# A change to a kernel

A Trainium2 kernel in raw Bass for eight cores. Each change is traced through the code before it is run; then its result is given, and at the end why.

## The inputs

From the reference program:

~~~python
kernel_name = 'mk_recurrent_d1_jaxref_2048_3e6a37'
~~~

The reference program's inputs, by name, type and shape, before any split over the cores:

~~~text
L0_attn_x: float32 [8, 2048, 2048]
L0_attn_Wq: float32 [2048, 4096]
L0_attn_Wk: float32 [2048, 1024]
L0_attn_Wv: float32 [2048, 512]
L0_attn_Wo: float32 [2048, 2048]
L0_attn_lq1: float32 [16, 128]
L0_attn_lq2: float32 [16, 128]
L0_attn_lk1: float32 [16, 128]
L0_attn_lk2: float32 [16, 128]
L0_attn_rms_w: float32 [128]
L0_ffn_w_up: float32 [4096, 2048]
L0_ffn_w_down: float32 [2048, 4096]
~~~

## The kernel

This version passes the check below. Parts that the changes do not touch are left out, as marked.

~~~python
import numpy as np
import ml_dtypes
import concourse.bass as bass
import concourse.mybir as mybir
from concourse.bass_utils import run_bass_kernel_spmd
from concourse.alu_op_type import AluOpType as AO
from contextlib import ExitStack
F32 = mybir.dt.float32
BF16 = mybir.dt.bfloat16
I8 = mybir.dt.int8
AF = mybir.ActivationFunctionType
AX = mybir.AxisListType.X
T = 2048
# ... lines 14 to 20 stand in the diff
NE = E // 128
NF2 = IFF // 128
NW_ELEM = float(E * IFF)
C0 = 1.0 / (127.0 ** 3 * 2048.0 * 64.0)
ISQ = float(1.0 / np.sqrt(128.0))
def _host_consts():
    th = 10000.0 ** (-np.arange(128, dtype=np.float64) / 128.0)
    ang = th[:, None] * np.arange(T, dtype=np.float64)[None, :]
    cos, sin = np.cos(ang), np.sin(ang)
    c_lo = np.concatenate([cos[0:64], cos[0:64]], 0).astype(np.float32)
    s_lo = np.concatenate([-sin[0:64], sin[0:64]], 0).astype(np.float32)
# ... lines 32 to 38 stand in the diff
    while v.max() > 0:
        par ^= (v & 1)
        v >>= 1
    h128 = np.where(par == 0, 1.0, -1.0)
    return {"c_lo": c_lo, "s_lo": s_lo, "c_hi": c_hi, "s_hi": s_hi, "tri": tri,
            "h128b": h128.astype(ml_dtypes.bfloat16),
# ... lines 45 to 51 stand in the diff
        b = h * 256
        cols += [b + 2 * j for j in range(64)] + [b + 2 * j + 1 for j in range(64)]
        cols += [b + 2 * j for j in range(64, 128)] + [b + 2 * j + 1 for j in range(64, 128)]
    return np.array(cols)
class Chain:
    def __init__(self, sem):
        self.sem, self.n = sem, 0
# ... lines 59 to 62 left out
def build_program():
# ... lines 64 to 69 left out
    wo = dt("wo", [E, E], F32, "ExternalInput")
    wupT = dt("wupT", [E, IFF], F32, "ExternalInput")
    wdnT = dt("wdnT", [IFF, E], F32, "ExternalInput")
    lqk = [dt(n, [128, 16], F32, "ExternalInput") for n in ("lq1", "lq2", "lk1", "lk2")]
# ... lines 74 to 87 stand in the diff
    qT_h = dt("qT_h", [128, H * 2 * T], BF16, "Internal")
    kT_h = dt("kT_h", [128, KVH * 2 * T], BF16, "Internal")
    v_h = dt("v_h", [128, KVH * T], BF16, "Internal")
    s_hbm = dt("s_hbm", [128, NE * T], BF16, "Internal")
    h2_h = dt("h2_h", [128, NF2 * T], F32, "Internal")
# ... lines 93 to 99 stand in the diff
        wsu_s = sbuf("wsu_s", [1, 1], F32)
        wsd_s = sbuf("wsd_s", [1, 1], F32)
# ... lines 102 to 115 stand in the diff
        _layernorm(nc, sem, dve, locals())
        _hadamard1(nc, sem, dve, locals())
        _project(nc, sem, dve, locals())
        with ExitStack() as pa:
            attT = pa.enter_context(nc.sbuf_tensor("attT", [128, H * T], BF16))
            _attention(nc, sem, dve, attT, locals())
            _wo(nc, sem, attT, locals())
# ... lines 123 to 128 left out
def _lambda(nc, sem, dve, g):
    loaded, mul, mm, ex, sub, rep = (sem("l_" + n) for n in
                                     ("ld", "mul", "mm", "ex", "sub", "rep"))
    with ExitStack() as ph:
        sb = lambda n, sh: ph.enter_context(nc.sbuf_tensor(n, sh, F32))
        pt = lambda n: ph.enter_context(nc.psum_tensor(n, [128, 512], F32))
        l = [sb(f"lam_l{i}", [128, 16]) for i in range(4)]
        row1, row2, lamrow = sb("row1", [1, 16]), sb("row2", [1, 16]), sb("lamrow", [1, 16])
        p0, p1, p2 = pt("p0"), pt("p1"), pt("p2")
        loads = [(g["tri_s"], g["trid"]), (g["h128b_s"], g["h128bd"]),
# ... lines 139 to 145 stand in the diff
                for d, s in loads:
                    e.dma_start(out=d[:, :], in_=s[:, :]).then_inc(loaded, 16)
            @blk.vector
            def _(e):
                e.wait_ge(loaded, 16 * len(loads))
                e.tensor_mul(l[0][:, :], l[0][:, :], l[2][:, :])
# ... lines 152 to 158 stand in the diff
                e.wait_ge(mul, 1)
                e.matmul(p0[0:1, 0:16], g["onc"][:, :], l[0][:, :], start=True, stop=True)
                e.matmul(p1[0:1, 0:16], g["onc"][:, :], l[1][:, :],
                         start=True, stop=True).then_inc(mm, 1)
                e.wait_ge(sub, 1)
                e.matmul(p2[:, 0:16], g["onr"][:, :], lamrow[:, :],
                         start=True, stop=True).then_inc(mm, 1)
            @blk.scalar
            def _(e):
                e.wait_ge(mm, 1)
# ... lines 169 to 175 stand in the diff
    wupT, wdnT = g["wupT"], g["wdnT"]
    tiles = [(wupT, r, c) for r in range(16) for c in range(2)] + \
            [(wdnT, r, 0) for r in range(32)]
    with ExitStack() as ph:
        sb = lambda n, sh: ph.enter_context(nc.sbuf_tensor(n, sh, F32))
        pt = lambda n: ph.enter_context(nc.psum_tensor(n, [128, 512], F32))
# ... lines 182 to 188 left out
        def load(e, par):
            for i in range(par, 64, 2):
# ... lines 191 to 193 left out
                e.dma_start(out=wst[par][:, :],
                            in_=w[r * 128:(r + 1) * 128,
                                  c * 2048:(c + 1) * 2048]).then_inc(ld[par], 16)
        with nc.Block() as blk:
            @blk.sync
            def _(e):
                load(e, 0)
            @blk.gpsimd
            def _(e):
                load(e, 1)
            @blk.vector
            def _(e):
# ... lines 206 to 210 left out
                for k in range(2):
                    e.reduce_sum(cols[k][:, :], acc[:, 32 * k:32 * k + 32],
                                 axis=AX).then_inc(col, 1)
                for k in range(2):
# ... lines 215 to 217 left out
                    e.reciprocal(rtmp[k][:, :], ws[k][:, :]).then_inc(rt, 1)
# ... lines 219 to 223 left out
            def _(e):
                for k in range(2):
                    e.wait_ge(col, k + 1)
                    e.matmul(pA[k][0:1, 0:1], g["onc"][:, :], cols[k][:, :],
                             start=True, stop=True).then_inc(mm, 1)
                for k in range(2):
                    e.wait_ge(rt, k + 1)
                    e.matmul(pC[k][:, 0:1], g["onr"][:, :], rtmp[k][:, :],
                             start=True, stop=True).then_inc(mm, 1)
            @blk.scalar
            def _(e):
                for k in range(2):
                    e.wait_ge(mm, 3 + k)
                    e.copy(out=rws[k][:, :], in_=pC[k][:, 0:1]).then_inc(rep, 1)
def _layernorm(nc, sem, dve, g):
    sq, vst, sr, xn, tp, cp = (sem("n_" + n) for n in ("sq", "var", "sd", "xn", "tp", "cp"))
    ld, sto = ([sem(f"n_{n}{i}") for i in range(2)] for n in ("ld", "st"))
    x, xnT_h = g["x"], g["xnT_h"]
    with ExitStack() as ph:
        sb = lambda n, sh, ty=F32: ph.enter_context(nc.sbuf_tensor(n, sh, ty))
        two = lambda n, sh, ty=F32: [sb(f"{n}{i}", sh, ty) for i in range(2)]
# ... lines 245 to 248 left out
        psT = [ph.enter_context(nc.psum_tensor(f"psT{i}", [128, 1024], BF16)) for i in range(4)]
        with nc.Block() as blk:
            @blk.sync
            def _(e):
                for t in range(16):
                    if t >= 2:
                        e.wait_ge(xn, t - 1)
                    e.dma_start(out=xt[t % 2][:, :],
                                in_=x[t * 128:(t + 1) * 128, :]).then_inc(ld[t % 2], 16)
            @blk.scalar
            def _(e):
                def copies(t):
# ... lines 261 to 263 left out
                    for f in range(16):
                        e.wait_ge(tp, 16 * t + f + 1)
                        e.copy(out=xstg[p][:, f * 128:(f + 1) * 128],
                               in_=psT[f % 4][:, 0:128]).then_inc(cp, 1)
# ... lines 268 to 299 left out
            def _(e):
                for t in range(16):
                    e.wait_ge(xn, t + 1)
                    for f in range(16):
                        n = 16 * t + f
                        if n >= 4:
                            e.wait_ge(cp, n - 3)
                        e.transpose(psT[f % 4][:, 0:128], xnbf[t % 2][:, f * 128:(f + 1) * 128],
                                    g["idn_s"][:, :]).then_inc(tp, 1)
            @blk.gpsimd
            def _(e):
                for t in range(16):
                    e.wait_ge(cp, 16 * (t + 1))
                    e.dma_start(out=xnT_h.rearrange("p (f t) -> p f t", f=16)[
                                    :, :, t * 128:(t + 1) * 128],
                                in_=xstg[t % 2][:, :].rearrange("p (f c) -> p f c", f=16)
                                ).then_inc(sto[t % 2], 16)
                for p in range(2):
                    e.wait_ge(sto[p], 16 * 8)
# ... lines 319 to 322 left out
        pairs = [(i, i | b) for i in range(nt) if not (i & b)]
# ... lines 324 to 348 left out
    mm, ev, bf, fold, tree, rep, qd = (
        sem("h_" + n) for n in ("mm", "ev", "bf", "fold", "tree", "rep", "q"))
# ... lines 351 to 354 left out
        sb = lambda n, sh, ty=F32: ph.enter_context(nc.sbuf_tensor(n, sh, ty))
# ... lines 356 to 412 left out
            def _(e):
                for tc in range(4):
                    if tc >= 2:
                        e.wait_ge(qd, tc - 1)
                    for f in range(16):
                        e.wait_ge(mm, 16 * tc + f + 1)
                        e.copy(out=W[(tc % 2) * 24 + f][:, :], in_=psH[f % 4][:, :]).then_inc(ev, 1)
# ... lines 420 to 453 left out
            def _(e):
                for tc in range(4):
                    e.wait_ge(qd, tc + 1)
                    for f in range(16):
                        e.dma_start(out=xq_h[:, f * T + tc * 512:f * T + (tc + 1) * 512],
                                    in_=qbf[tc % 2][:, f * 512:(f + 1) * 512]).then_inc(sto[tc % 2], 16)
                for b in range(2):
                    e.wait_ge(sto[b], 16 * 32)
def _project(nc, sem, dve, g):
# ... lines 463 to 468 left out
    qT_h, kT_h, v_h = g["qT_h"], g["kT_h"], g["v_h"]
    OTS = [("k", 0, 0), ("k", 0, 1), ("v", 0, 0)] + [("q", h, c) for h in range(4) for c in range(2)]
    with ExitStack() as ph:
        sb = lambda n, sh, ty=F32: ph.enter_context(nc.sbuf_tensor(n, sh, ty))
# ... lines 473 to 496 left out
        with nc.Block() as blk:
# ... lines 498 to 511 left out
            def _(e):
                def weights(gr):
# ... lines 514 to 526 left out
                    for o in range(8):
                        for ec in range(16):
                            col = gr * 1024 + o * 128
# ... lines 530 to 534 left out
                for gr, tc, kind, h, c, n, r in order():
# ... lines 536 to 544 left out
                    else:
                        e.wait_ge(rope, r + 1)
                        to, col = (kT_h, gr * 2 + c) if kind == "k" else (qT_h, (4 * gr + h) * 2 + c)
# ... lines 548 to 554 left out
            def _(e):
                nv = 0
                for gr, tc, kind, h, c, n, r in order():
                    p, xp = gr % 2, (gr * 4 + tc) % 2
                    if n % 44 == 0:
                        e.wait_ge(wl[p], 16 * 176 * (gr // 2 + 1))
                    if n % 11 == 0:
                        e.wait_ge(xl[xp], 16 * 16 * ((gr * 4 + tc) // 2 + 1))
                    if n >= 4:
                        e.wait_ge(ev, ev_total(n - 3))
                    w, col = {"k": (wkst[p], c * 2048), "v": (wvst[p], 0),
# ... lines 566 to 571 left out
                    if kind == "v":
                        e.wait_ge(ev, n + 1)
                        for i in range(4):
                            if nv >= 4:
                                e.wait_ge(vcp, nv - 3)
                            e.transpose(psV[i][:, 0:128], vbfb[:, i * 128:(i + 1) * 128],
                                        g["idn_s"][:, :]).then_inc(vtp, 1)
                            nv += 1
            @blk.scalar
            def _(e):
                nv = 0
                for gr, tc, kind, h, c, n, r in order():
                    e.wait_ge(mm, n + 1)
                    if kind == "v":
                        if nv:
                            e.wait_ge(vtp, nv)
                        e.copy(out=vbfb[:, :], in_=psP[n % 4][:, :]).then_inc(ev, 1)
                        for i in range(4):
# ... lines 590 to 592 left out
                            e.copy(out=vstg[i][:, :], in_=psV[i][:, 0:128]).then_inc(vcp, 1)
                            nv += 1
                    else:
# ... lines 596 to 600 left out
                        e.copy(out=Xs[b][64:128, :], in_=psP[n % 4][0:64, :]).then_inc(ev, 1)
            @blk.vector
            def _(e):
                e.wait_ge(tab, 16 * 4)
                for gr, tc, kind, h, c, n, r in order():
# ... lines 606 to 608 left out
                    sl = slice(tc * 512, (tc + 1) * 512)
                    e.wait_ge(ev, n + 1)
                    if r >= 3:
                        e.wait_ge(qst[b], 16 * (r // 3))
                    e.tensor_mul(m1b[b][:, :], Xc[b][:, :], ctab[c][:, sl])
# ... lines 614 to 869 stand in the diff
    sto = [sem(f"o_st{i}") for i in range(4)]
    wo, s_hbm = g["wo"], g["s_hbm"]
    with ExitStack() as ph:
        wost = [ph.enter_context(nc.sbuf_tensor(f"wost{i}", [128, 2048], BF16)) for i in range(3)]
        sstg = [ph.enter_context(nc.sbuf_tensor(f"sstg{i}", [128, 512], BF16)) for i in range(4)]
        psS = [ph.enter_context(nc.psum_tensor(f"psS{i}", [128, 512], F32)) for i in range(4)]
        with nc.Block() as blk:
# ... lines 877 to 911 left out
            def _(e):
                for n in range(64):
                    e.wait_ge(mm, n + 1)
                    if n >= 4:
                        e.wait_ge(sto[n % 4], 16 * (n // 4))
                    e.copy(out=sstg[n % 4][:, :], in_=psS[n % 4][:, :]).then_inc(ev, 1)
def _up(nc, sem, g):
# ... lines 919 to 922 left out
    with ExitStack() as ph:
        sb = lambda n, sh, ty=F32: ph.enter_context(nc.sbuf_tensor(n, sh, ty))
# ... lines 925 to 931 left out
        with nc.Block() as blk:
            @blk.sync
            def _(e):
                for f in range(16):
                    e.dma_start(out=xqs[:, f * T:(f + 1) * T],
                                in_=xq_h[:, f * T:(f + 1) * T]).then_inc(xl, 16)
                for o in range(NF2):
                    if o >= 3:
                        e.wait_ge(i8d, o - 2)
                    for ec in range(16):
                        e.dma_start(out=wstg[o % 3][:, ec * 128:(ec + 1) * 128],
                                    in_=wupT[ec * 128:(ec + 1) * 128, o * 128:(o + 1) * 128]
                                    ).then_inc(wl[o % 3], 16)
            @blk.scalar
            def _(e):
                def ternary(o):
# ... lines 948 to 950 left out
                    e.activation(i8sl[o % 3][:, :], wstg[o % 3][:, :], AF.Copy,
                                 scale=g["rwsu"][:, :]).then_inc(i8d, 1)
# ... lines 953 to 995 left out
            def _(e):
                for o in range(NF2):
                    for tc in range(4):
                        e.wait_ge(tt, 4 * o + tc + 1)
                        e.dma_start(out=h2_h[:, o * T + tc * 512:o * T + (tc + 1) * 512],
                                    in_=h2b[tc][:, :]).then_inc(sto[tc], 16)
                for tc in range(4):
                    e.wait_ge(sto[tc], 16 * 32)
def _hadamard2(nc, sem, dve, K2, g):
    ld, mm, ev, bf, fold, tree, rep, qd = (sem("g_" + n) for n in
                                           ("ld", "mm", "ev", "bf", "fold", "tree", "rep", "q"))
    h2_h, mrow1, betar, combo = g["h2_h"], g["mrow1"], g["betar"], g["combo"]
    with ExitStack() as ph:
        sb = lambda n, sh, ty=F32: ph.enter_context(nc.sbuf_tensor(n, sh, ty))
# ... lines 1010 to 1048 left out
            def _(e):
                for n in range(8 * NF2):
                    e.wait_ge(mm, n + 1)
                    e.copy(out=W[n % NF2][:, :], in_=psH[n % 4][:, 0:256]).then_inc(ev, 1)
# ... lines 1053 to 1088 left out
def _down(nc, sem, K2, g):
    brm, brc, wl, i8d, cl, mm, us, gs, sgd, tp, xa = (
        sem("d_" + n) for n in ("brm", "brc", "wl", "i8", "cl", "mm", "us", "gs", "sg", "tp",
                                "xa"))
    sl_, xl, sto = ([sem(f"d_{n}{i}") for i in range(2)] for n in ("sl", "xl", "st"))
    wdnT, s_hbm, x, out, betar = g["wdnT"], g["s_hbm"], g["x"], g["out"], g["betar"]
    with ExitStack() as ph:
        sb = lambda n, sh, ty=F32: ph.enter_context(nc.sbuf_tensor(n, sh, ty))
# ... lines 1097 to 1107 left out
        with nc.Block() as blk:
            @blk.sync
            def _(e):
                for o in range(16):
                    if o:
                        e.wait_ge(i8d, o)
                    for ec in range(32):
                        e.dma_start(out=wst2[:, ec * 128:(ec + 1) * 128],
                                    in_=wdnT[ec * 128:(ec + 1) * 128, o * 128:(o + 1) * 128]
                                    ).then_inc(wl, 16)
# ... lines 1118 to 1124 left out
                def turn(n):
                    b = n % 2
                    e.wait_ge(sgd, n + 1)
                    for i in range(4):
                        k = 4 * n + i
                        if k >= 3:
                            e.wait_ge(xa, k - 2)
                        e.transpose(psX[k % 3][:, 0:128], sgb[b][:, i * 128:(i + 1) * 128],
                                    g["idn_s"][:, :]).then_inc(tp, 1)
# ... lines 1134 to 1148 left out
            def _(e):
                def ternary(o):
# ... lines 1151 to 1153 left out
                    e.activation(i8s2[:, :], wst2[:, :], AF.Copy,
                                 scale=g["rwsd"][:, :]).then_inc(i8d, 1)
                for tc in range(4):
                    e.wait_ge(brm, tc + 1)
                    e.copy(out=brep[:, tc * 512:(tc + 1) * 512], in_=psB[:, :]).then_inc(brc, 1)
# ... lines 1159 to 1167 left out
            def _(e):
                def clip(o):
# ... lines 1170 to 1172 left out
                    e.tensor_scalar(tsl2[o % 2][:, :], i8s2[:, :], 1.0, -1.0,
                                    AO.min, AO.max).then_inc(cl, 1)
                def add_x(n):
# ... lines 1176 to 1179 left out
                    for i in range(4):
                        k = 4 * n + i
                        e.wait_ge(tp, k + 1)
# ... lines 1183 to 1186 left out
                for o in range(16):
                    if o + 1 < 16:
                        clip(o + 1)
                    for tc in range(4):
# ... lines 1191 to 1201 left out
                        if n >= 2:
                            e.wait_ge(tp, 4 * (n - 1))
# ... lines 1204 to 1231 left out
def _prep_inputs(L0_attn_x, L0_attn_Wq, L0_attn_Wk, L0_attn_Wv, L0_attn_Wo,
                 L0_attn_lq1, L0_attn_lq2, L0_attn_lk1, L0_attn_lk2,
                 L0_attn_rms_w, L0_ffn_w_up, L0_ffn_w_down):
    cons = _host_consts()
# ... lines 1236 to 1242 left out
    base = {
# ... lines 1244 to 1247 left out
        "lk2": np.ascontiguousarray(np.asarray(L0_attn_lk2, dtype=f32).T),
        "rmsw": np.ascontiguousarray(np.asarray(L0_attn_rms_w, dtype=f32).reshape(128, 1)),
        "c_lo": cons["c_lo"], "s_lo": cons["s_lo"],
        "c_hi": cons["c_hi"], "s_hi": cons["s_hi"],
# ... lines 1252 to 1258 stand in the diff
    for b in range(8):
        m = dict(base)
        m["x"] = np.ascontiguousarray(xs[b])
        in_maps.append(m)
# ... lines 1263 to 1272 left out
~~~

## The check

Each version is built for the chip and then run in the instruction-level simulator with its race detector on. The run must end, and the outputs must be finite and agree with the reference within bounds. A version can fail by a data race, a semaphore race, a deadlock, NaN or inf, wrong values, a read of memory that it has not written, or a refusal by the build. The simulator fills memory that was never written with NaN and refuses most reads of bytes that still belong to an earlier tile. The race detector takes semaphore waits and drains, with what follows from them, as order. Queue order serves between TensorE's matmuls and transposes, except in the row-tile case below; on another engine it does not order a compute instruction's write after an earlier compute instruction's read, whatever the distance. It also counts as data races, when nothing orders them, two engines on one PSUM bank and 32-partition quadrant, reads included; two matmuls from different row tiles of one tiling mode into one bank and quadrant; and two Pool instructions in which different Q7 cores both read or both write the same 16 partitions, the cores being counted from each operand's start partition. A wait on an engine's compute instruction covers its earlier compute instructions. Most reads of SBUF or PSUM bytes last written under another tensor's name are refused, padding included.

## Change 1, to the kernel above

~~~diff
--- before.py
+++ after.py
@@ -14,7 +14,7 @@
 E = 2048
 H = 16
 KVH = 4
-NEG = -1e30
+NEG = -1e34
 LAM = 0.8 - 0.6 * float(np.exp(-0.3 * 0))
 CR = 1.0 - LAM
 IFF = 4096
@@ -32,7 +32,7 @@
     c_hi = np.concatenate([cos[64:128], cos[64:128]], 0).astype(np.float32)
     s_hi = np.concatenate([-sin[64:128], sin[64:128]], 0).astype(np.float32)
     tri = np.where(np.arange(128)[None, :] > np.arange(128)[:, None],
-                   np.float32(NEG), np.float32(0.0)).astype(np.float32)
+                   NEG, 0.0).astype(ml_dtypes.bfloat16)
     ii, jj = np.meshgrid(np.arange(128), np.arange(128), indexing="ij")
     v = (ii & jj).astype(np.int64)
     par = np.zeros((128, 128), dtype=np.int64)
@@ -45,7 +45,9 @@
             "h128f": h128.astype(np.float32),
             "idn": np.eye(128).astype(ml_dtypes.bfloat16),
             "ones_r": np.ones((1, 128), dtype=np.float32),
-            "ones_c": np.ones((128, 1), dtype=np.float32)}
+            "ones_c": np.ones((128, 1), dtype=np.float32),
+            "ones": np.ones((128, 128), dtype=np.float32),
+            "epsidn": (128.0 * 1e-8 * np.eye(128)).astype(np.float32)}
 def _perm_cols(nheads):
     cols = []
     for h in range(nheads):
@@ -74,14 +76,15 @@
     rmswd = dt("rmsw", [128, 1], F32, "ExternalInput")
     cd = [dt("c_lo", [128, T], F32, "ExternalInput"), dt("c_hi", [128, T], F32, "ExternalInput")]
     sd = [dt("s_lo", [128, T], F32, "ExternalInput"), dt("s_hi", [128, T], F32, "ExternalInput")]
-    trid = dt("trid", [128, 128], F32, "ExternalInput")
+    trid = dt("trid", [128, 128], BF16, "ExternalInput")
     h128bd = dt("h128bd", [128, 128], BF16, "ExternalInput")
     h128fd = dt("h128fd", [128, 128], F32, "ExternalInput")
     idnd = dt("idnd", [128, 128], BF16, "ExternalInput")
     ones_rd = dt("ones_rd", [1, 128], F32, "ExternalInput")
     ones_cd = dt("ones_cd", [128, 1], F32, "ExternalInput")
     eps1d = dt("eps1d", [128, 1], F32, "ExternalInput")
-    eps2d = dt("eps2d", [128, 1], F32, "ExternalInput")
+    onesd = dt("onesd", [128, 128], F32, "ExternalInput")
+    epsidnd = dt("epsidnd", [128, 128], F32, "ExternalInput")
     out = dt("out", [T, E], F32, "ExternalOutput")
     xnT_h = dt("xnT_h", [128, NE * T], BF16, "Internal")
     xq_h = dt("xq_h", [128, NE * T], BF16, "Internal")
@@ -93,7 +96,7 @@
     with ExitStack() as st:
         sbuf = lambda n, sh, ty: st.enter_context(nc.sbuf_tensor(n, sh, ty))
         sem = lambda n: st.enter_context(nc.semaphore(n))
-        lamrep = sbuf("lamrep", [128, 16], F32)
+        neglam = sbuf("neglam", [128, 16], F32)
         rms_s = sbuf("rms_s", [128, 1], F32)
         rwsu = sbuf("rwsu", [128, 1], F32)
         rwsd = sbuf("rwsd", [128, 1], F32)
@@ -102,14 +105,15 @@
         combo = sbuf("combo", [1, 1], F32)
         mrow1 = sbuf("mrow1", [1, T], F32)
         betar = sbuf("betar", [1, T], F32)
-        tri_s = sbuf("tri_s", [128, 128], F32)
+        tri_s = sbuf("tri_s", [128, 128], BF16)
         h128b_s = sbuf("h128b_s", [128, 128], BF16)
         h128f_s = sbuf("h128f_s", [128, 128], F32)
         idn_s = sbuf("idn_s", [128, 128], BF16)
         onr = sbuf("onr", [1, 128], F32)
         onc = sbuf("onc", [128, 1], F32)
         eps1_s = sbuf("eps1_s", [128, 1], F32)
-        eps2_s = sbuf("eps2_s", [128, 1], F32)
+        ones_s = sbuf("ones_s", [128, 128], F32)
+        epsidn_s = sbuf("epsidn_s", [128, 128], F32)
         dve = Chain(sem("dve_own"))
         _lambda(nc, sem, dve, locals())
         _weight_means(nc, sem, dve, locals())
@@ -139,7 +143,7 @@
                  (g["h128f_s"], g["h128fd"]), (g["idn_s"], g["idnd"]),
                  (g["onr"], g["ones_rd"]), (g["onc"], g["ones_cd"]),
                  (g["rms_s"], g["rmswd"]), (g["eps1_s"], g["eps1d"]),
-                 (g["eps2_s"], g["eps2d"])] + list(zip(l, g["lqk"]))
+                 (g["ones_s"], g["onesd"]), (g["epsidn_s"], g["epsidnd"])] + list(zip(l, g["lqk"]))
         with nc.Block() as blk:
             @blk.sync
             def _(e):
@@ -152,7 +156,8 @@
                 e.tensor_mul(l[1][:, :], l[1][:, :], l[3][:, :]).then_inc(mul, 1)
                 e.wait_ge(ex, 1)
                 dve(e, e.tensor_sub(lamrow[:, :], row1[:, :], row2[:, :]))
-                e.tensor_scalar_add(lamrow[:, :], lamrow[:, :], float(LAM)).then_inc(sub, 1)
+                e.tensor_scalar(lamrow[:, :], lamrow[:, :], float(LAM), -1.0, AO.add,
+                                AO.mult).then_inc(sub, 1)
             @blk.tensor
             def _(e):
                 e.wait_ge(loaded, 16 * len(loads))
@@ -169,7 +174,7 @@
                 e.activation(row1[:, :], p0[0:1, 0:16], AF.Exp)
                 e.activation(row2[:, :], p1[0:1, 0:16], AF.Exp).then_inc(ex, 1)
                 e.wait_ge(mm, 2)
-                e.copy(out=g["lamrep"][:, :], in_=p2[:, 0:16]).then_inc(rep, 1)
+                e.copy(out=g["neglam"][:, :], in_=p2[:, 0:16]).then_inc(rep, 1)
 def _weight_means(nc, sem, dve, g):
     ld = [sem("w_ld0"), sem("w_ld1")]
     red, col, mm, rt, rep = (sem("w_" + n) for n in ("red", "col", "mm", "rt", "rep"))
@@ -614,256 +619,241 @@
                     dve(e, e.tensor_mul(Xs[b][:, :], Xs[b][:, :], stab[c][:, sl]))
                     e.tensor_add(qkst[b][:, :], m1b[b][:, :], Xs[b][:, :]).then_inc(rope, 1)
 def _attention(nc, sem, dve, attT, g):
-    ptd, msd, tad = (sem("a_" + n) for n in ("ptd", "msd", "tad"))
     kvl, ql = ([sem(f"a_{n}{i}") for i in range(2)] for n in ("kvl", "ql"))
-    emm, tpp, att, row, rpm = (sem("a_" + n) for n in ("emm", "tpp", "att", "row", "rpm"))
-    tri, dif, pn, evv, zer, ats, tau = (sem("a_" + n) for n in
-                                        ("tri", "dif", "pn", "evv", "zer", "ats", "tau"))
-    exs, exp2, evs, sqs, msc, tsq = (sem("a_" + n) for n in
-                                     ("exs", "exp2", "evs", "sqs", "msc", "tsq"))
+    en, ex = ([sem(f"a_{n}{c}") for c in range(2)] for n in ("en", "ex"))
+    dg, dif, ysd, dzd, tp, tv = (sem("a_" + n) for n in ("dg", "dif", "ysd", "dzd", "tp", "tv"))
+    av, ar, sqd, ss, lnd, rsd, atd = (sem("a_" + n) for n in
+                                      ("av", "ar", "sq", "ss", "ln", "rs", "at"))
     kT_h, qT_h, v_h, tri_s, idn_s = g["kT_h"], g["qT_h"], g["v_h"], g["tri_s"], g["idn_s"]
-    onr, onc = g["onr"], g["onc"]
+    NT, NM, SK = 256, 64, 2
     with ExitStack() as ph:
-        sb = lambda n, sh, ty=F32, **kw: ph.enter_context(nc.sbuf_tensor(n, sh, ty, **kw))
+        sb = lambda n, sh, ty=F32: ph.enter_context(nc.sbuf_tensor(n, sh, ty))
+        pt = lambda n, sh, ty=F32: ph.enter_context(nc.psum_tensor(n, sh, ty))
         kg = [sb(f"kg{i}", [128, 2 * T], BF16) for i in range(2)]
         vg = [sb(f"vg{i}", [128, T], BF16) for i in range(2)]
         qh = [sb(f"qh{i}", [128, 2 * T], BF16) for i in range(2)]
-        e0b, e1b = sb("e0b", [128, 2 * T], BF16), sb("e1b", [128, 2 * T], BF16)
-        Pf, Pb = sb("Pf", [128, T], BF16), sb("Pb", [128, 8 * T], BF16)
-        PT = sb("PT", [128, 16 * 512], BF16, is_transpose_dest=True)
-        A0, A1 = sb("A0", [128, 8]), sb("A1", [128, 8])
-        S0, S1, SZ, r0, lr1, r2 = (sb(n, [128, 2]) for n in ("S0", "S1", "SZ", "r0", "lr1", "r2"))
-        sqb, msb, taub = sb("sqb", [128, 512]), sb("msb", [128, 512]), sb("taub", [128, 512])
-        msrow, taurow = sb("msrow", [1, 512]), sb("taurow", [1, 1024])
-        pt = lambda n, sh, ty=F32: ph.enter_context(nc.psum_tensor(n, sh, ty))
-        psE0 = [pt(f"psE0{i}", [128, 512]) for i in range(2)]
-        psE1 = [pt(f"psE1{i}", [128, 512]) for i in range(2)]
-        psT4 = [pt(f"psT4{i}", [128, 1024], BF16) for i in range(2)]
-        psAt, psRo = pt("psAt", [128, 512]), pt("psRo", [128, 512])
-        pairs, odd, even, c0 = {}, {}, {}, [0, 0, 0]
-        for m in range(64):
-            for qs in range(4):
-                qt = 4 * (m % 4) + qs
-                pairs[m, qs], odd[m, qs], even[m, qs] = c0
-                c0 = [c0[0] + qt // 4 + 1, c0[1] + (qt + 1) // 2, c0[2] + (qt + 2) // 2]
-            pairs[m, 4], odd[m, 4], even[m, 4] = c0
-        n_sc = lambda k: k // 2
-        n_ve = lambda k: (k + 1) // 2
-        def evacuated(e, k):
-            if n_sc(k):
-                e.wait_ge(evs, n_sc(k))
-            if n_ve(k):
-                e.wait_ge(evv, n_ve(k))
-        def width(qt, kc):
-            return 512 if kc < qt // 4 else (qt % 4 + 1) * 128
-        def evac_list(m, qs):
-            qt = 4 * (m % 4) + qs
-            return [(kt, odd[m, qs] + i) for i, kt in enumerate(range(1, qt + 1, 2))]
+        eb = [[sb(f"eb{c}{i}", [128, T], BF16) for i in range(3)] for c in range(2)]
+        P = [sb(f"P{i}", [128, T], BF16) for i in range(2)]
+        PT = [sb(f"PT{i}", [128, 16, 512], BF16) for i in range(2)]
+        Za, Zs, R, cf, Z2 = sb("Za", [128, 16]), sb("Zs", [128, 8]), sb("R", [128, 8]), \
+            sb("cf", [128, 4]), sb("Z2", [128, 4])
+        dz = [sb(f"dz{i}", [128, 512]) for i in range(2)]
+        araw = [sb(f"araw{i}", [128, 512]) for i in range(2)]
+        sqb = [sb(f"sqb{i}", [128, 512]) for i in range(2)]
+        lnb = sb("lnb", [128, 512])
+        rsb = [sb(f"rsb{i}", [128, 512]) for i in range(2)]
+        psE = [pt(f"psE{c}", [128, 1024]) for c in range(2)]
+        psT = [pt(f"psT{i}", [128, 8, 128], BF16) for i in range(2)]
+        psAt, psSS = pt("psAt", [128, 512]), pt("psSS", [128, 512])
+        pieces, first = [], [0]
+        for t in range(NT):
+            qt = t % 16
+            pieces.append([(b, min(8, qt + 1 - b)) for b in range(0, qt + 1, 8)])
+            first.append(first[-1] + len(pieces[t]))
         with nc.Block() as blk:
             @blk.sync
             def _(e):
-                for m in range(64):
-                    h, qc = m // 4, m % 4
+                for h in range(16):
                     gr = h // 4
-                    if m % 16 == 0:
+                    if h % 4 == 0:
                         if gr >= 2:
-                            e.wait_ge(att, 16 * (gr - 1))
+                            e.wait_ge(av, 16 * (gr - 1))
                         p = gr % 2
-                        e.dma_start(out=kg[p][:, 0:T],
-                                    in_=kT_h[:, 2 * gr * T:(2 * gr + 1) * T]).then_inc(kvl[p], 16)
-                        e.dma_start(out=kg[p][:, T:2 * T],
-                                    in_=kT_h[:, (2 * gr + 1) * T:(2 * gr + 2) * T]).then_inc(kvl[p], 16)
+                        e.dma_start(out=kg[p][:, :],
+                                    in_=kT_h[:, 2 * gr * T:(2 * gr + 2) * T]).then_inc(kvl[p], 16)
                         e.dma_start(out=vg[p][:, :],
                                     in_=v_h[:, gr * T:(gr + 1) * T]).then_inc(kvl[p], 16)
-                    if qc == 0:
-                        if h >= 2:
-                            e.wait_ge(emm, pairs[4 * (h - 1), 0])
+                    if h >= 2:
+                        e.wait_ge(en[1], first[16 * (h - 1)])
+                    e.dma_start(out=qh[h % 2][:, :],
+                                in_=qT_h[:, 2 * h * T:(2 * h + 2) * T]).then_inc(ql[h % 2], 16)
+            @blk.tensor
+            def _(e):
+                def energies(t):
+                    h, qt = t // 16, t % 16
+                    kp, qp = kg[(h // 4) % 2], qh[h % 2]
+                    if qt == 0:
+                        e.wait_ge(ql[h % 2], 16 * (h // 2 + 1))
+                    if t % 64 == 0:
+                        e.wait_ge(kvl[(h // 4) % 2], 32 * (h // 8 + 1))
+                    for i, (b, nb) in enumerate(pieces[t]):
+                        n = first[t] + i
                         for c in range(2):
-                            e.dma_start(out=qh[h % 2][:, c * T:(c + 1) * T],
-                                        in_=qT_h[:, (2 * h + c) * T:(2 * h + c + 1) * T]
-                                        ).then_inc(ql[h % 2], 16)
-                    for qs in range(4):
-                        qt = 4 * qc + qs
-                        sl = (qc % 2) * 4 + qs
-                        e.wait_ge(pn, 4 * m + qs + 1)
+                            if n:
+                                e.wait_ge(ex[c], n)
+                            for b4 in range(0, nb, 4):
+                                k = min(4, nb - b4)
+                                col = c * T + (b + b4) * 128
+                                diag = b + b4 + k == qt + 1
+                                op = e.matmul(psE[c][:, b4 * 128:(b4 + k) * 128],
+                                              qp[:, c * T + qt * 128:c * T + (qt + 1) * 128],
+                                              kp[:, col:col + k * 128], start=True, stop=not diag)
+                                if diag:
+                                    op = e.matmul(psE[c][:, (b4 + k - 1) * 128:(b4 + k) * 128],
+                                                  idn_s[:, :], tri_s[:, :], start=False, stop=True)
+                            op.then_inc(en[c], 1)
+                def turn(t):
+                    for i, (b, nb) in enumerate(pieces[t]):
+                        n = first[t] + i
+                        e.wait_ge(ysd, t + 1)
+                        if n >= 2:
+                            e.wait_ge(tv, n - 1)
+                        for j in range(nb):
+                            op = e.transpose(psT[n % 2][:, j, :],
+                                             P[t % 2][:, (b + j) * 128:(b + j + 1) * 128],
+                                             idn_s[:, :])
+                        op.then_inc(tp, 1)
+                def values(m, part):
+                    gr, nk = m // 16, 4 * (m % 4) + 4
+                    lo, hi = nk * part // 3, nk * (part + 1) // 3
+                    if part == 0:
+                        e.wait_ge(tv, first[4 * m + 4])
                         if m:
-                            e.wait_ge(att, m)
-                        for kt in range(0, qt + 1, 2):
-                            e.dma_start_transpose(
-                                PT[:, kt * 512 + qs * 128:kt * 512 + (qs + 1) * 128],
-                                Pb[:, sl * T + kt * 128:sl * T + (kt + 1) * 128]).then_inc(ptd, 16)
-                    e.wait_ge(msc, m + 1)
-                    e.dma_start(out=msb[m:m + 1, :], in_=msrow[0:1, :]).then_inc(msd, 16)
-                e.wait_ge(msd, 16 * 64)
-                for s in range(32):
-                    e.wait_ge(tau, 1)
-                    if s:
-                        e.wait_ge(rpm, 2 * s)
-                    e.dma_start(out=taurow[0:1, :].rearrange("p (r c) -> p r c", r=2),
-                                in_=taub[2 * s:2 * s + 2, :]).then_inc(tad, 16)
-            @blk.tensor
-            def _(e):
-                for m in range(64):
+                            e.wait_ge(ar, m)
+                    for kt in range(lo, hi):
+                        q0 = max(0, kt - (nk - 4)) * 128
+                        op = e.matmul(psAt[:, q0:512], vg[gr % 2][:, kt * 128:(kt + 1) * 128],
+                                      PT[m % 2][:, kt, q0:512], start=(kt == 0), stop=(kt == nk - 1))
+                    if part == 2:
+                        op.then_inc(av, 1)
+                def sumsq(m):
+                    e.wait_ge(sqd, m + 1)
+                    e.wait_ge(dzd, 4 * (m + 1))
+                    if m:
+                        e.wait_ge(lnd, m)
+                    e.matmul(psSS[:, :], g["ones_s"][:, :], sqb[m % 2][:, :], start=True, stop=False)
+                    e.matmul(psSS[:, :], g["ones_s"][:, :], dz[m % 2][:, :],
+                             start=False, stop=True).then_inc(ss, 1)
+                energies(0)
+                for s in range(NT + 12):
+                    if s >= 3 and s - 3 < NT:
+                        turn(s - 3)
+                    m, part = divmod(s - 7, 4)
+                    if 0 <= m < NM:
+                        if part < 3:
+                            values(m, part)
+                        else:
+                            sumsq(m)
+                    if s + 1 < NT:
+                        energies(s + 1)
+            @blk.scalar
+            def _(e):
+                def first_exp(t):
+                    for i, (b, nb) in enumerate(pieces[t]):
+                        n = first[t] + i
+                        for c in range(2):
+                            e.wait_ge(en[c], n + 1)
+                            a = (t % 4) * 4 + 2 * i + c
+                            e.activation(eb[c][t % 3][:, b * 128:(b + nb) * 128],
+                                         psE[c][:, 0:nb * 128], AF.Exp, scale=ISQ,
+                                         accum_out=Za[:, a:a + 1]).then_inc(ex[c], 1)
+                def second_exp(t):
+                    ks, r = (t % 16 + 1) * 128, t % 4
+                    e.wait_ge(dif, t + 1)
+                    if t >= 2:
+                        e.wait_ge(tp, first[t - 1])
+                    if t >= 4:
+                        e.wait_ge(dzd, t - 3)
+                    e.activation(P[t % 2][:, 0:ks], eb[0][t % 3][:, 0:ks], AF.Exp,
+                                 scale=R[:, 2 * r:2 * r + 1],
+                                 accum_out=Z2[:, r:r + 1]).then_inc(ysd, 1)
+                def inv_rms(m):
+                    e.wait_ge(ss, m + 1)
+                    e.activation(lnb[:, :], psSS[:, :], AF.Ln,
+                                 scale=1.0 / (128.0 * CR * CR)).then_inc(lnd, 1)
+                    if m >= 2:
+                        e.wait_ge(atd, m - 1)
+                    e.wait_ge(lnd, m + 1)
+                    e.activation(rsb[m % 2][:, :], lnb[:, :], AF.Exp,
+                                 scale=-0.5).then_inc(rsd, 1)
+                for s in range(NT + 12):
+                    if s < NT:
+                        first_exp(s)
+                    if s >= SK and s - SK < NT:
+                        second_exp(s - SK)
+                    m, part = divmod(s - 11, 4)
+                    if part == 0 and 0 <= m < NM:
+                        inv_rms(m)
+            @blk.vector
+            def _(e):
+                def combine(t):
+                    h, ks, r, sl = t // 16, (t % 16 + 1) * 128, t % 4, t % 3
+                    one, two, four = slice(r, r + 1), slice(2 * r, 2 * r + 2), 4 * r
+                    e0, e1 = eb[0][sl], eb[1][sl]
+                    e.wait_ge(ex[0], first[t + 1])
+                    e.wait_ge(ex[1], first[t + 1])
+                    z = Za[:, four:four + 2]
+                    if len(pieces[t]) == 2:
+                        dve(e, e.tensor_add(Zs[:, two], z, Za[:, four + 2:four + 4]))
+                        z = Zs[:, two]
+                    dve(e, e.reciprocal(R[:, two], z))
+                    dve(e, e.scalar_tensor_tensor(cf[:, one], R[:, 2 * r + 1:2 * r + 2],
+                                                  g["neglam"][:, h:h + 1], z[:, 0:1],
+                                                  AO.mult, AO.mult))
+                    dve(e, e.tensor_scalar(e1[:, 0:ks], e1[:, 0:ks], cf[:, one], None, AO.mult))
+                    e.wait_ge(dg, t + 1)
+                    e.tensor_add(e0[:, 0:ks], e0[:, 0:ks], e1[:, 0:ks]).then_inc(dif, 1)
+                def evacuate(t):
+                    m, q = t // 4, t % 4
+                    for i, (b, nb) in enumerate(pieces[t]):
+                        n = first[t] + i
+                        e.wait_ge(tp, n + 1)
+                        if m >= 2:
+                            e.wait_ge(av, m - 1)
+                        e.tensor_copy(PT[m % 2][:, b:b + nb, q * 128:(q + 1) * 128],
+                                      psT[n % 2][:, 0:nb, :]).then_inc(tv, 1)
+                def raw(m):
+                    e.wait_ge(av, m + 1)
+                    if m >= 2:
+                        e.wait_ge(sqd, m - 1)
+                    e.tensor_copy(araw[m % 2][:, :], psAt[:, :]).then_inc(ar, 1)
+                def normed(m):
                     h, qc = m // 4, m % 4
-                    gr = h // 4
-                    kp, qp = kg[gr % 2], qh[h % 2]
-                    if qc == 0:
-                        e.wait_ge(ql[h % 2], 32 * (h // 2 + 1))
-                    if m % 16 == 0:
-                        e.wait_ge(kvl[gr % 2], 48 * (gr // 2 + 1))
-                    for qs in range(4):
-                        qt = 4 * qc + qs
-                        for kc in range(qt // 4 + 1):
-                            n = pairs[m, qs] + kc
-                            cw = width(qt, kc)
-                            if n >= 2:
-                                e.wait_ge(exs, n - 1)
-                            e.matmul(psE0[n % 2][:, 0:cw], qp[:, qt * 128:(qt + 1) * 128],
-                                     kp[:, kc * 512:kc * 512 + cw], start=True, stop=True)
-                            e.matmul(psE1[n % 2][:, 0:cw], qp[:, T + qt * 128:T + (qt + 1) * 128],
-                                     kp[:, T + kc * 512:T + kc * 512 + cw],
-                                     start=True, stop=True).then_inc(emm, 1)
-                        sl = (qc % 2) * 4 + qs
-                        e.wait_ge(pn, 4 * m + qs + 1)
-                        for kt, k in evac_list(m, qs):
-                            if k >= 2:
-                                evacuated(e, k - 1)
-                            e.transpose(psT4[k % 2][:, 0:128],
-                                        Pb[:, sl * T + kt * 128:sl * T + (kt + 1) * 128],
-                                        idn_s[:, :]).then_inc(tpp, 1)
-                    e.wait_ge(ptd, 16 * even[m, 4])
-                    evacuated(e, odd[m, 4])
-                    e.wait_ge(zer, m + 1)
-                    if m:
-                        e.wait_ge(ats, m)
-                    for kt in range(4 * qc + 4):
-                        op = e.matmul(psAt[:, :], vg[gr % 2][:, kt * 128:(kt + 1) * 128],
-                                      PT[:, kt * 512:(kt + 1) * 512],
-                                      start=(kt == 0), stop=(kt == 4 * qc + 3))
-                    op.then_inc(att, 1)
-                    e.wait_ge(sqs, m + 1)
-                    if m:
-                        e.wait_ge(msc, m)
-                    e.matmul(psRo[0:1, :], onc[:, :], sqb[:, :], start=True,
-                             stop=True).then_inc(row, 1)
-                for r in range(64):
-                    if r % 2 == 0:
-                        e.wait_ge(tad, 16 * (r // 2 + 1))
-                    if r == 0:
-                        e.wait_ge(msc, 64)
-                    else:
-                        e.wait_ge(ats, 64 + r)
-                    e.matmul(psRo[:, :], onr[:, :], taurow[0:1, (r % 2) * 512:(r % 2 + 1) * 512],
-                             start=True, stop=True).then_inc(rpm, 1)
-            @blk.scalar
-            def _(e):
-                for m in range(64):
-                    qc = m % 4
-                    for qs in range(4):
-                        qt = 4 * qc + qs
-                        q = 4 * m + qs
-                        par = qt % 2
-                        if q >= 2:
-                            e.wait_ge(pn, q - 1)
-                        for kc in range(qt // 4 + 1):
-                            n = pairs[m, qs] + kc
-                            cw = width(qt, kc)
-                            if kc == qt // 4:
-                                e.wait_ge(tri, q + 1)
-                            else:
-                                e.wait_ge(emm, n + 1)
-                            o = par * T + kc * 512
-                            e.activation(e0b[:, o:o + cw], psE0[n % 2][:, 0:cw], AF.Exp, scale=ISQ,
-                                         accum_out=A0[:, par * 4 + kc:par * 4 + kc + 1])
-                            e.activation(e1b[:, o:o + cw], psE1[n % 2][:, 0:cw], AF.Exp, scale=ISQ,
-                                         accum_out=A1[:, par * 4 + kc:par * 4 + kc + 1]
-                                         ).then_inc(exs, 1)
-                        e.wait_ge(dif, q + 1)
-                        if q:
-                            e.wait_ge(pn, q)
-                        ks = (qt + 1) * 128
-                        e.activation(Pf[:, 0:ks], e0b[:, par * T:par * T + ks], AF.Exp,
-                                     accum_out=SZ[:, par:par + 1]).then_inc(exp2, 1)
-                        for kt, k in evac_list(m, qs):
-                            if k % 2 == 0:
-                                continue
-                            e.wait_ge(tpp, k + 1)
-                            if m:
-                                e.wait_ge(att, m)
-                            e.copy(out=PT[:, kt * 512 + qs * 128:kt * 512 + (qs + 1) * 128],
-                                   in_=psT4[k % 2][:, 0:128]).then_inc(evs, 1)
-                    e.wait_ge(att, m + 1)
-                    if m:
-                        e.wait_ge(row, m)
-                    e.activation(sqb[:, :], psAt[:, :], AF.Square).then_inc(sqs, 1)
-                    e.wait_ge(row, m + 1)
-                    if m:
-                        e.wait_ge(msd, 16 * m)
-                    e.copy(out=msrow[0:1, :], in_=psRo[0:1, :]).then_inc(msc, 1)
-                e.wait_ge(msd, 16 * 64)
-                e.activation(taub[0:64, :], msb[0:64, :], AF.Sqrt, scale=1.0 / (128.0 * CR * CR),
-                             bias=g["eps2_s"][0:64, :]).then_inc(tsq, 1)
-            @blk.vector
-            def _(e):
-                for m in range(64):
-                    h, qc = m // 4, m % 4
-                    for qs in range(4):
-                        qt = 4 * qc + qs
-                        q = 4 * m + qs
-                        par = qt % 2
-                        n = pairs[m, qs] + qt // 4
-                        cw = width(qt, qt // 4)
-                        one = slice(par, par + 1)
-                        e.wait_ge(emm, n + 1)
-                        e.tensor_add(psE0[n % 2][:, cw - 128:cw], psE0[n % 2][:, cw - 128:cw],
-                                     tri_s[:, :])
-                        e.tensor_add(psE1[n % 2][:, cw - 128:cw], psE1[n % 2][:, cw - 128:cw],
-                                     tri_s[:, :]).then_inc(tri, 1)
-                        nch = qt // 4 + 1
-                        e.wait_ge(exs, n + 1)
-                        e.reduce_sum(S0[:, one], A0[:, par * 4:par * 4 + nch], axis=AX)
-                        dve(e, e.reduce_sum(S1[:, one], A1[:, par * 4:par * 4 + nch], axis=AX))
-                        e.reciprocal(r0[:, one], S0[:, one])
-                        dve(e, e.reciprocal(lr1[:, one], S1[:, one]))
-                        dve(e, e.tensor_mul(lr1[:, one], lr1[:, one], g["lamrep"][:, h:h + 1]))
-                        sl = slice(par * T, par * T + (qt + 1) * 128)
-                        e.tensor_scalar(e1b[:, sl], e1b[:, sl], lr1[:, one], None, AO.mult)
-                        dve(e, e.tensor_scalar(e0b[:, sl], e0b[:, sl], r0[:, one], None, AO.mult))
-                        dve(e, e.tensor_sub(e0b[:, sl], e0b[:, sl], e1b[:, sl]))
-                        dg = slice(par * T + qt * 128, par * T + (qt + 1) * 128)
-                        e.tensor_add(e0b[:, dg], e0b[:, dg], tri_s[:, :]).then_inc(dif, 1)
-                        e.wait_ge(exp2, q + 1)
-                        dve(e, e.reciprocal(r2[:, one], SZ[:, one]))
-                        if m >= 2:
-                            e.wait_ge(att, m - 1)
-                        pb = ((qc % 2) * 4 + qs) * T
-                        e.tensor_scalar(Pb[:, pb:pb + (qt + 1) * 128], Pf[:, 0:(qt + 1) * 128],
-                                        r2[:, one], None, AO.mult).then_inc(pn, 1)
-                        for kt, k in evac_list(m, qs):
-                            if k % 2 == 1:
-                                continue
-                            e.wait_ge(tpp, k + 1)
-                            if m:
-                                e.wait_ge(att, m)
-                            e.tensor_copy(PT[:, kt * 512 + qs * 128:kt * 512 + (qs + 1) * 128],
-                                          psT4[k % 2][:, 0:128]).then_inc(evv, 1)
-                    zb = [(kt, qs) for kt in range(4 * qc + 4) for qs in range(4) if 4 * qc + qs < kt]
-                    if m:
-                        e.wait_ge(att, m)
-                    for kt, qs in zb:
-                        op = e.memset(PT[:, kt * 512 + qs * 128:kt * 512 + (qs + 1) * 128], 0.0)
-                    op.then_inc(zer, 1)
-                    e.wait_ge(sqs, m + 1)
-                    e.tensor_scalar(attT[:, h * T + qc * 512:h * T + (qc + 1) * 512], psAt[:, :],
-                                    g["rms_s"][:, :], None, AO.mult).then_inc(ats, 1)
-                e.wait_ge(tsq, 1)
-                e.reciprocal(taub[0:64, :], taub[0:64, :]).then_inc(tau, 1)
-                e.wait_ge(ats, 64)
-                for r in range(64):
-                    h, qc = r // 4, r % 4
-                    sl = slice(h * T + qc * 512, h * T + (qc + 1) * 512)
-                    e.wait_ge(rpm, r + 1)
-                    e.tensor_mul(attT[:, sl], attT[:, sl], psRo[:, :]).then_inc(ats, 1)
+                    e.wait_ge(rsd, m + 1)
+                    e.wait_ge(ar, m + 1)
+                    e.scalar_tensor_tensor(attT[:, h * T + qc * 512:h * T + (qc + 1) * 512],
+                                           araw[m % 2][:, :], g["rms_s"][:, :], rsb[m % 2][:, :],
+                                           AO.mult, AO.mult).then_inc(atd, 1)
+                for s in range(NT + 14):
+                    if s >= 3 and s - 3 < NT:
+                        evacuate(s - 3)
+                    m, part = divmod(s - 9, 4)
+                    if part == 0 and 0 <= m < NM:
+                        raw(m)
+                    m, part = divmod(s - 12, 4)
+                    if part == 0 and 0 <= m < NM:
+                        normed(m)
+                    if s < NT:
+                        combine(s)
+            @blk.gpsimd
+            def _(e):
+                def diagonal(t):
+                    qt = t % 16
+                    e.wait_ge(ex[0], first[t + 1])
+                    d = eb[0][t % 3][:, qt * 128:(qt + 1) * 128]
+                    e.tensor_tensor(d, d, tri_s[:, :], AO.add).then_inc(dg, 1)
+                def eps_diagonal(t):
+                    m, q, r = t // 4, t % 4, t % 4
+                    e.wait_ge(ysd, t + 1)
+                    if m >= 2:
+                        e.wait_ge(ss, m - 1)
+                    e.tensor_scalar(dz[m % 2][:, q * 128:(q + 1) * 128], g["epsidn_s"][:, :],
+                                    Z2[:, r:r + 1], Z2[:, r:r + 1],
+                                    AO.mult, AO.mult).then_inc(dzd, 1)
+                def squares(m):
+                    e.wait_ge(ar, m + 1)
+                    if m >= 2:
+                        e.wait_ge(ss, m - 1)
+                    e.tensor_tensor(sqb[m % 2][:, :], araw[m % 2][:, :], araw[m % 2][:, :],
+                                    AO.mult).then_inc(sqd, 1)
+                for s in range(NT + 14):
+                    if s < NT:
+                        diagonal(s)
+                    if s >= SK + 1 and s - SK - 1 < NT:
+                        eps_diagonal(s - SK - 1)
+                    m, part = divmod(s - 9, 4)
+                    if part == 0 and 0 <= m < NM:
+                        squares(m)
 def _wo(nc, sem, attT, g):
     mm, ev = sem("o_mm"), sem("o_ev")
     wl = [sem(f"o_wl{i}") for i in range(3)]
@@ -1252,7 +1242,7 @@
         "trid": cons["tri"], "h128bd": cons["h128b"], "h128fd": cons["h128f"],
         "idnd": cons["idn"], "ones_rd": cons["ones_r"], "ones_cd": cons["ones_c"],
         "eps1d": np.full((128, 1), 1e-5, dtype=f32),
-        "eps2d": np.full((128, 1), 1e-8 / (CR * CR), dtype=f32),
+        "onesd": cons["ones"], "epsidnd": cons["epsidn"],
     }
     xs = np.asarray(L0_attn_x, dtype=f32)
     in_maps = []
~~~

### Trace

1. The hunks, in order.
 - `NEG` becomes -1e34, and `tri` becomes bf16.
 - New constants `ones` and `epsidn`.
 - `trid`/`tri_s` become BF16; `eps2` is replaced by `ones_s` and `epsidn_s` [128,128] F32.
 - `lamrep` becomes `neglam`, with the sign folded into a `tensor_scalar`.
 - The load list grows by one.
 - `_attention` is rewritten as a skewed pipeline: `eb[c][0..2]`, `P`, `PT`, `psE`, `psT`, `psAt`, `psSS`, semaphores en/ex/dg/dif/ysd/dzd/tp/tv/av/ar/sqd/ss/lnd/rsd/atd.
 - The host inputs follow.

2. Constants. `loads` is counted by `len(loads)`, so 13 or 14 entries make no difference. `ones_s`, `epsidn_s` and `tri_s` are loaded under their own names. `neglam` holds -(row1-row2+LAM), copied from `p2` by ScalarE and read only in a later block. Scaled by R = 1/z0, -1e34 still drives the exponential to 0 for any ordinary z0.

3. Space, in bytes per partition.
 - kg 16384, vg 8192, qh 16384, eb 24576, P 8192, PT 32768, the five fp32 families dz/araw/sqb/lnb/rsb 18432, small 160: 125088.
 - attT 65536 brings 190624.
 - Kernel-wide: mrow1 and betar 16384, the square and row constants 2816, neglam 64 and a few 4-byte columns, about 19300, or about 19550 if each column were padded to 32.
 - Total about 210200 against about 208 KiB. It fits by under 3 KiB.
 - PSUM: psE takes 2+2 banks, psT 1+1, psAt 1, psSS 1, eight in all.

4. Mathematics. cf = R1·(-lam)·z0, so R0·(E0 + cf·E1) is the wanted difference. P stays unnormalised; `dz` adds 128e-8·Z2² at column q through the ones matmul, and Ln then Exp(-0.5) gives the inverse root with CR. For m = 0, nk = 4 and q0 = kt·128, so `psAt` is fully started at kt = 0 and PT is read only where q·128 ≥ q0, the blocks `evacuate` wrote. Values agree.

5. Could it deadlock? At tensor step s, `turn(s-3)` needs `second_exp(s-3)`, on ScalarE at step s-1, after `first_exp(s-1)`, whose energies were issued at tensor step s-2. `second_exp(t)` needs `dif` t+1 from VectorE step t, and `tp` from `turn(t-2)` at tensor step t+1. `raw(m)` on VectorE step 4m+9 needs `values(m,2)` at tensor step 4m+9, whose `turn(4m+6)` needs `second_exp(4m+6)` and the evacuation of step 4m+8. `inv_rms(63)` falls at step 263 and `normed(63)` at 264, within 268 and 270 trips. No cycle appears.

6. Small slots. `Za` slot t%4: `first_exp(t)` follows ScalarE's earlier `wait_ge(dif, t-2)`, issued in `second_exp(t-3)`, so the combine of t-4 is done. `R` slot: VectorE waits `ex` of t, which lies after `second_exp(t-4)` on ScalarE. `Z2`: `wait_ge(dzd, t - 3)` covers its Pool reader. `P[t%2]`: `tp` at first[t-1] covers the transposes of t-2. These are ordered.

7. `lnb`: does the next Ln overwrite it while Exp(m) reads? Ln(m+1) waits `ss` m+2, which needs `sqd` m+2, which needs `ar` m+2 from `raw(m+1)`; VectorE issues that after `normed(m)`, which waited `rsd` m+1. The chain carries the read. `araw` reuse on VectorE has `dve` waits of combine between `normed(m-2)` and `raw(m)`.

8. `eb[1][t%3]`: its readers are VectorE multiplies and adds, finished by `dif` of t-3, which ScalarE waited. The new write is ordered after them.

9. `eb[0][t%3]` has another reader, ScalarE's own `second_exp(t-3)`: `e.activation(P[t % 2][:, 0:ks], eb[0][t % 3][:, 0:ks], ...)`. What orders `first_exp(t)`'s write after it? Take t = 3. ScalarE issues first_exp(2), second_exp(0), then first_exp(3), which writes `eb[0][0]` columns 0:512; second_exp(0) reads `eb[0][0]` columns 0:128. The only wait before the write is `e.wait_ge(en[c], n + 1)`, that is en[0] ≥ 4. Energies(3) is issued at tensor step 2, where no `turn` runs; its wait is ex[c] ≥ 3, given by first_exp(2). That activation stands before second_exp(0) in the queue, so its completion says nothing of second_exp(0).

10. Could another chain cover it? `ysd` ≥ 1 is waited by `turn(0)` at tensor step 3, after energies(3), and by `eps_diagonal(0)` at Pool step 3; neither feeds en[0] ≥ 4. ScalarE itself waits `dif` 1 before second_exp(0), which precedes the read and does not follow it. A middle trip, t = 20: energies(20) runs at tensor step 19 after `turn(16)`, which waited ysd ≥ 17, covering second_exp(16); the reader in question is second_exp(17), ysd 18. ScalarE step 19 also holds `inv_rms(2)`, whose `wait_ge(lnd, 3)` covers it by accident; t = 21 has no inv_rms at step 20, and `turn(17)` gives ysd 18 where second_exp(18) needs 19. Last, t = 255: turn(251) gives 252, needed 253; step 254 has no inv_rms since 243 is not a multiple of 4. The pair remains unordered on most trips. The Trainium skill calls ScalarE's queue strict FIFO, but it also keeps issue and completion apart, and the check states that queue order does not put a write after an earlier read there.

11. Remaining places. `psE[c]` is freed by `ex[c]`, and ScalarE is its only reader. `psT` and `psAt` are read by VectorE alone under tp/tv and av/ar, and `psSS` by ScalarE under ss/lnd. Pool's in-place diagonal add waits `ex[0]`, and VectorE waits `dg` before its add. Pool touches no PSUM.

12. Weighing: arithmetic, space and progress hold. The fault is the three-deep `eb[0]` ring, refilled by ScalarE with no wait covering its own second exponential three tiles earlier, met first at t = 3 and on every schedule because no semaphore path exists. The forecast is a data race.

Verdict before the run: it fails with a data race (chance of passing: 8 in 100).

### Result

The version was refused by the build.

~~~text
ValueError: Tensor name 'psT0' already used (TensorDebugInfo(tensor_name='psT0', format='NC', shape=VecI64([128, 1024])))
  line 1260, in kernel: nc = build_program()
  line 125, in build_program: _attention(nc, sem, dve, attT, locals())
  line 646, in _attention: psT = [pt(f"psT{i}", [128, 8, 128], BF16) for i in range(2)]
  line 631, in <lambda>: pt = lambda n, sh, ty=F32: ph.enter_context(nc.psum_tensor(n, sh, ty))
~~~

## Trying a fix

The build refuses a second tensor named `psT0`. `_layernorm` allocates `psT{i}`, i = 0 to 3, as [128, 1024], the shape in the message; `_hadamard1` and `_project` follow, then `_attention`. Line 646 there reuses the names, 0 and 1, as [128, 8, 128]. Closing the first ExitStack frees space, not names. The old attention used `psT4{i}`; the change's new list brought the clash. Every attention tensor needs a name of its own. Prefixing inside `sb` and `pt` covers `psT1`, plus any likely clash with left-out names; renaming one list would not. Hidden behind the refusal stands the race of steps 9 and 10: `first_exp(3)` rewrites `eb[0][0]` with nothing covering `second_exp(0)`. ScalarE must first wait for `ysd` ≥ t - 2, which that reader itself supplies.

~~~diff
--- before.py
+++ after.py
@@ -628,6 +628,6 @@
     NT, NM, SK = 256, 64, 2
     with ExitStack() as ph:
-        sb = lambda n, sh, ty=F32: ph.enter_context(nc.sbuf_tensor(n, sh, ty))
-        pt = lambda n, sh, ty=F32: ph.enter_context(nc.psum_tensor(n, sh, ty))
+        sb = lambda n, sh, ty=F32: ph.enter_context(nc.sbuf_tensor("att_" + n, sh, ty))
+        pt = lambda n, sh, ty=F32: ph.enter_context(nc.psum_tensor("att_" + n, sh, ty))
         kg = [sb(f"kg{i}", [128, 2 * T], BF16) for i in range(2)]
         vg = [sb(f"vg{i}", [128, T], BF16) for i in range(2)]
@@ -740,4 +740,6 @@
             def _(e):
                 def first_exp(t):
+                    if t >= 3:
+                        e.wait_ge(ysd, t - 2)
                     for i, (b, nb) in enumerate(pieces[t]):
                         n = first[t] + i
~~~

The prefix changes names only, so the SBUF total near 210200 of about 212,800 bytes and the eight PSUM banks stay. The `ysd` wait names `second_exp(t - 3)`, already ahead in ScalarE's queue, so it adds no cycle and orders the `eb[0]` rewrite. The other rings recount as ordered, including `araw` at the tail, where `normed(62)` waits `ar` 63. What remains is the thin space margin, left-out allocations and the looseness of values under the new bf16 mask; a pass is likely. Chance of passing: 80 in 100.

The patched version passed the check.

The pass confirms that the two hunks together build and satisfy the check; it was not run on a chip. The names are cured. No run reported the race or tested the `ysd` wait alone. The breadth of the prefix guesses at left-out names: renaming the `psT` list alone would free both `psT0` and `psT1`. "ScalarE must first wait" is too strong, since `energies(t)` could wait instead.

## Why change 1 failed

The deciding rule comes from the build's message: a tensor name stays used in one program after its context ends. Before the change, `pt(f"psT4{i}", ...)` kept the names apart; the Python variable name `psT` is irrelevant.

For the race that the trace found, and that no run showed, the rule is the check's: on ScalarE, queue order does not put a write after an earlier read. The removed code put `e.wait_ge(pn, q - 1)` before its exponentials, and VectorE raised `pn` only after waiting `exp2` of that tile, so the old `e0b` rewrite was ordered.

On a chip. The build refuses this version, so no program exists and nothing reaches a chip.

The trace in hindsight. Step 3 was the place: it counted `psT 1+1` among the banks but never expanded `f"psT{i}"` into names or compared them with the printed `_layernorm` allocation. No step asked whether a name is free again once the older context has closed. Step 12 then forecast a data race, though a refusal by the build comes before any race.

Steps 9 and 10 recount correctly, but the build never reached that race, and the patched version carries the `ysd` wait, so no run shows it. Step 3's sum, 125088 and then 190624, also recounts. Step 7's reason for `araw` fails at m = 63: `normed(61)` stands at VectorE step 256 and `raw(63)` at step 261, where no `combine` runs. There the order comes from `e.wait_ge(ar, m + 1)` in `normed(62)`, so its conclusion holds.

To carry over. When a rewritten phase renames its tensors, expand every new name string and compare it with the names of every other tensor in the same program, later phases and closed contexts included, before tracing any ordering.
